# A change to a kernel

A Trainium2 kernel in Tile for eight cores. Each change is traced through the code before it is run; then its result is given, and at the end why.

## The inputs

From the reference program:

~~~python
kernel_name = 'mk_hybrid_d1_jaxref_r8_ff60ff'
~~~

The reference program's inputs, by name, type and shape, before any split over the cores:

~~~text
L0_attn_a_x: bfloat16 [8, 256, 256]
L0_attn_a_q_a_w: bfloat16 [192, 256]
L0_attn_a_q_b_w: bfloat16 [2048, 192]
L0_attn_a_kv_a_w: bfloat16 [128, 256]
L0_attn_a_kv_b_w: bfloat16 [3072, 64]
L0_attn_a_o_w: bfloat16 [256, 2048]
L0_attn_b_wq: bfloat16 [256, 16, 128]
L0_attn_b_wk: bfloat16 [256, 16, 128]
L0_attn_b_wv: bfloat16 [256, 16, 128]
L0_attn_b_wo: bfloat16 [16, 128, 256]
L0_ffn_Wg: bfloat16 [8, 256, 256]
L0_ffn_Wu: bfloat16 [8, 256, 256]
L0_ffn_Wd: bfloat16 [8, 256, 256]
L0_ffn_Wr: bfloat16 [256, 8]
L0_ffn_temperature: bfloat16 [1]
~~~

## The kernel

This version passes the check below.

~~~python
from collections import deque
import numpy as np
import ml_dtypes
from concourse import mybir
import concourse.bass as bass
F = mybir.dt.float32
B = mybir.dt.bfloat16
A = mybir.ActivationFunctionType
O = mybir.AluOpType
E = mybir.EngineType
BF = ml_dtypes.bfloat16
CENTER = 1.0 / np.e
LOWER = 0.5 - np.log(4.0 / 3.0)
def input_shard_spec():
    every = ("core_a", "core_b", "hbm")
    return {"L0_attn_a_x": (every, None, None), "L0_attn_a_o_w": (None, every)}
def _consts():
    ident = np.eye(128, dtype=np.float32)
    perm = np.zeros((128, 384), np.float32)
    for j in range(64):
        perm[j, j] = perm[j, 64 + j] = 1.0
        perm[64 + j, 128 + j] = perm[64 + j, 192 + j] = 1.0
    for i in range(32):
        for base in (256, 320):
            perm[64 + 2 * i + 1, base + 2 * i] = -1.0
            perm[64 + 2 * i, base + 2 * i + 1] = 1.0
    t = np.arange(256, dtype=np.float32)[None, :]
    tha = (1.0 / 10000.0 ** (np.arange(0, 64, 2, dtype=np.float32) / 64)).astype(np.float32)
    anga = tha[(np.arange(128) % 64) // 2][:, None] * t
    thb = np.power(np.float32(10000.0), -np.arange(64, dtype=np.float32) / 64)
    angb = thb[np.arange(128) % 64][:, None] * t
    c0 = np.concatenate([ident, perm], 1).astype(BF)
    c1 = np.concatenate([np.cos(anga), np.sin(anga), np.cos(angb), np.sin(angb), -np.sin(angb)], 1).astype(BF)
    return c0, c1
def kernel(tc, ins, outs):
    nc = tc.nc
    V, S, G, T = nc.vector, nc.scalar, nc.gpsimd, nc.tensor
    out = outs[0]
    c0, c1 = _consts()
    c0d = nc.inline_tensor(c0, name="const_perm")
    c1d = nc.inline_tensor(c1, name="const_rope")
    with tc.sbuf_pool(name="wts", bufs=1) as wp, tc.sbuf_pool(name="acts", bufs=1) as ap_, \
            tc.sbuf_pool(name="work", bufs=4) as wk, tc.sbuf_pool(name="work6", bufs=6) as wk6, tc.sbuf_pool(name="work8", bufs=10) as w8, tc.sbuf_pool(name="work2", bufs=2) as w2p, tc.sbuf_pool(name="small", bufs=4) as sm, tc.psum_pool(name="ps", bufs=8) as pp:
        def ps(shape, dt=F):
            return pp.tile(shape, dt, tag="ps", name="ps")
        def bc(ap, n):
            return ap.unsqueeze(1).to_broadcast([128, n, ap.shape[-1]])
        ow = wp.tile([128, 2, 256], B, name="ow")
        nc.gpsimd.dma_start(out=ow[:], in_=ins["L0_attn_a_o_w"].rearrange("(c p) f -> p c f", p=128))
        kvbv = wp.tile([128, 2, 64], B, name="kvbv")
        pid = nc.gpsimd.partition_id()
        mine_v = ins["L0_attn_a_kv_b_w"].rearrange("(r i j) c -> r j i c", i=2, j=192)[bass.ds(pid, 1), 64:192]
        nc.gpsimd.dma_start(out=kvbv[:], in_=mine_v.rearrange("o j i c -> (o j) i c"))
        x0 = ap_.tile([128, 2, 256], B, name="x0")
        nc.sync.dma_start(out=x0[:], in_=ins["L0_attn_a_x"][0].rearrange("(t p) e -> p t e", p=128))
        C0 = wp.tile([128, 512], B, name="C0")
        nc.scalar.dma_start(out=C0[:], in_=c0d[:, :])
        kva = wp.tile([128, 256], B, name="kva")
        nc.sync.dma_start(out=kva[:], in_=ins["L0_attn_a_kv_a_w"][:, :])
        qa = wp.tile([96, 2, 256], B, name="qa")
        nc.scalar.dma_start(out=qa[:], in_=ins["L0_attn_a_q_a_w"].rearrange("(t p) e -> p t e", p=96))
        kvb = ins["L0_attn_a_kv_b_w"].rearrange("(h j) c -> j h c", j=192)
        bd = wp.tile([128, 16, 128], B, name="bd")
        nc.scalar.dma_start(out=bd[0:64, :, 0:64], in_=kvb[0:64])
        qb = [wp.tile([128, 4, 192], B, name=f"qb{g}") for g in range(4)]
        qbv = ins["L0_attn_a_q_b_w"].rearrange("(h p) r -> p h r", p=128)
        C1 = wp.tile([128, 5, 256], B, name="C1")
        c1v = c1d[:, :].rearrange("p (a t) -> p a t", a=5)
        for g in range(4):
            nc.sync.dma_start(out=qb[g][:], in_=qbv[:, g * 4:(g + 1) * 4, :])
            if g == 0:
                nc.sync.dma_start(out=C1[:, 0:2, :], in_=c1v[:, 0:2, :])
        wr = wp.tile([128, 2, 8], B, name="wr")
        nc.sync.dma_start(out=wr[:], in_=ins["L0_ffn_Wr"].rearrange("(c p) e -> p c e", p=128))
        tmp_t = wp.tile([128, 1], B, name="tmp_t")
        nc.sync.dma_start(out=tmp_t[:], in_=ins["L0_ffn_temperature"][None, :].to_broadcast([128, 1]))
        wg = wp.tile([128, 2, 8, 256], B, name="wg")
        wu = wp.tile([128, 2, 8, 256], B, name="wu")
        wd = wp.tile([128, 2, 8, 256], B, name="wd")
        for e0 in (0, 4):
            for wt, nm in ((wg, "L0_ffn_Wg"), (wu, "L0_ffn_Wu"), (wd, "L0_ffn_Wd")):
                for c in range(2):
                    nc.sync.dma_start(out=wt[:, c, e0:e0 + 4, :],
                                      in_=ins[nm][e0:e0 + 4].rearrange("e (c p) f -> c p e f", p=128)[c])
        nc.sync.dma_start(out=C1[:, 2:5, :], in_=c1v[:, 2:5, :])
        wq = wp.tile([128, 2, 2, 16, 64], B, name="wq")
        wk_ = wp.tile([128, 2, 2, 16, 64], B, name="wk")
        wv = wp.tile([128, 2, 2048], B, name="wv")
        wo = wp.tile([128, 16, 256], B, name="wo")
        for wt, nm in ((wq, "L0_attn_b_wq"), (wk_, "L0_attn_b_wk")):
            src = ins[nm].rearrange("(c p) h (eo d) -> c p eo h d", p=128, eo=2)
            for c in range(2):
                for eo in range(2):
                    nc.sync.dma_start(out=wt[:, c, eo], in_=src[c][:, eo])
        nc.sync.dma_start(out=wv[:], in_=ins["L0_attn_b_wv"].rearrange("(c p) h d -> p c (h d)", p=128))
        nc.sync.dma_start(out=wo[:], in_=ins["L0_attn_b_wo"].rearrange("h p m -> p h m"))
        ident = C0[:, 0:128]
        perm = C0[:, 128:512]
        cosa, sina, cosb = C1[:, 0, :], C1[:, 1, :], C1[:, 2, :]
        sinpm = C1[:, 3:5, :]
        msched = tc.manual_schedule(engines={E.PE, E.Activation, E.DVE, E.Pool})
        msched.__enter__()
        wrm = wp.tile([128, 512], B, name="wrm")
        V.memset(wrm[:], 0.0)
        mhalf = wp.tile([128, 1], F, name="mhalf")
        G.memset(mhalf[:], -0.5)
        V.memset(bd[0:64, :, 64:128], 0.0)
        V.memset(bd[64:128, :, 0:64], 0.0)
        m8c = [wp.tile([128, 8], F, name=f"m8c{i}") for i in range(2)]
        for m in m8c:
            V.memset(m[:], -2.0)
        cbias = wp.tile([128, 1], F, name="cbias")
        V.memset(cbias[:], 0.5 - CENTER)
        dmy = wp.tile([128, 1], F, name="dmy")
        V.memset(dmy[:], 0.0)
        cv = ap_.tile([128, 2, 65], B, name="cv")
        vs = [ap_.tile([128, 16, 129], B, name=f"vs{t}") for t in range(2)]
        wr32 = wp.tile([128, 2, 8], F, name="wr32")
        id32 = wp.tile([128, 128], F, name="id32")
        hrtmp = wp.tile([128, 1], F, name="hrtmp")
        def preload(func):
            S.activation(sm.tile([128, 1], F, name="dmo", tag="dmo")[:], dmy[:], func)
        pw_ = ps([128, 512])
        def warm(n):
            for _ in range(n):
                T.matmul(pw_[:], lhsT=wrm[:, 0:128], rhs=wrm[:], start=True, stop=True)
        bg = deque()
        def tick(n=1):
            for _ in range(n):
                if bg:
                    bg.popleft()()
        def flush():
            while bg:
                tick()
        def ln_ops(xt, xn):
            st = sm.tile([128, 6], F, name="st", tag="st")
            mv = sm.tile([128, 2], F, name="mv", tag="mv")
            rs = sm.tile([128, 1], F, name="rs", tag="rs")
            return [
                lambda: V.bn_stats(st[:], xt),
                lambda: V.bn_aggr(mv[:], st[:]),
                lambda: (V.tensor_scalar(rs[:], mv[:, 1:2], 1e-5, None, op0=O.add),
                         G.tensor_tensor(rs[:], rs[:], mhalf[:], op=O.pow)),
                lambda: V.tensor_scalar(xn[:], xt, mv[:, 0:1], rs[:], op0=O.subtract, op1=O.mult),
            ]
        def lnT(xn, xnT, x32=None):
            pt = ps([128, 2, 128], xn.dtype)
            for c in range(2):
                T.transpose(pt[:, c, :], xn[:, c * 128:(c + 1) * 128], ident if x32 is None else id32[:])
            S.copy(xnT, pt[:])
            if x32 is not None:
                S.copy(x32, pt[:])
        def route_ops(x32, t, wb):
            def tl(nm, n=8):
                return sm.tile([128, n], F, name=nm, tag="r_" + nm)
            th, nd, m1, w0, mx, mr, fb, se = [tl(n) for n in ("th", "nd", "m1", "w0", "mx", "mr", "fb", "se")]
            tt = tl("tt", 16)
            ws, ne, S1 = [tl(n, 1) for n in ("ws", "ne", "S1")]
            w = sm.tile([128, 8], B, name="w", tag="r_w")
            def spread(e0):
                pw = ps([128, 4, 128])
                for j in range(4):
                    T.matmul(pw[:, j, :], lhsT=w[:, e0 + j:e0 + j + 1].to_broadcast([128, 128]), rhs=ident, start=True, stop=True)
                S.copy(wb[:, e0:e0 + 4, :], pw[:])
            def first():
                z = ps([128, 8])
                for c in range(2):
                    T.matmul(z[:], lhsT=x32[:, c, :], rhs=wr32[:, c, :], start=c == 0, stop=c == 1)
                S.activation(th[:], z[:], A.Tanh, scale=hrtmp[:])
            return [
                first,
                lambda: (S.activation(nd[:], th[:], A.Abs, scale=0.5, bias=cbias[:]),
                         V.tensor_scalar(m1[:], th[:], 2.0 * LOWER - 1.0, None, op0=O.is_ge)),
                lambda: (S.activation(tt[:, 0:8], nd[:], A.Tanh, scale=5.0),
                         S.activation(tt[:, 8:16], nd[:], A.Tanh, scale=0.5 / 0.3),
                         V.scalar_tensor_tensor(m1[:], th[:], 0.0, m1[:], op0=O.is_le, op1=O.mult)),
                lambda: V.tensor_scalar(tt[:], tt[:], 1.0, 0.5, op0=O.add, op1=O.mult),
                lambda: V.reciprocal(tt[:], tt[:]),
                lambda: (V.max(mx[:], tt[:, 8:16]),
                         V.scalar_tensor_tensor(w0[:], tt[:, 0:8], 1.0, m1[:], op0=O.subtract, op1=O.mult, accum_out=ws[:])),
                lambda: V.tensor_copy(m8c[t][:, 0:2], mx[:, 0:2]),
                lambda: (V.match_replace(out=mr[:], in_to_replace=m8c[t][:], in_values=tt[:, 8:16], imm_value=1.0),
                         V.tensor_scalar(ne[:], ws[:], 1e-8, None, op0=O.is_lt)),
                lambda: V.tensor_tensor(fb[:], tt[:, 8:16], mr[:], op=O.subtract),
                lambda: V.scalar_tensor_tensor(se[:], fb[:], ne[:], w0[:], op0=O.mult, op1=O.add, accum_out=S1[:]),
                lambda: V.tensor_scalar(S1[:], S1[:], 1e-8, None, op0=O.max),
                lambda: V.reciprocal(S1[:], S1[:]),
                lambda: V.tensor_scalar(w[:], se[:], S1[:], None, op0=O.mult),
            ], (lambda: spread(0), lambda: spread(4))
        def gu(xnT, e, hU, between=lambda: None):
            pg = ps([128, 2, 2, 128])
            for i, wt in enumerate((wg, wu)):
                for f in range(2):
                    for c in range(2):
                        T.matmul(pg[:, i, f, :], lhsT=wt[:, c, e, f * 128:(f + 1) * 128], rhs=xnT[:, c, :], start=c == 0, stop=c == 1)
            sg = wk6.tile([128, 2, 128], B, name="sg", tag="s1")
            S.activation(sg[:], pg[:, 0], A.Silu)
            between()
            V.tensor_tensor(hU[:], pg[:, 1], sg[:], op=O.mult)
        def weigh(en, hT, hU, wb, e):
            en.tensor_tensor(hT[:], hU[:], bc(wb[:, e, :], 2), op=O.mult)
        def down(po, hT, e):
            for f in range(2):
                T.matmul(po[:], lhsT=hT[:, f, :], rhs=wd[:, f, e, :], start=e == 0 and f == 0, stop=e == 7 and f == 1)
        def ffn_plain(xs, xo):
            for t in range(2):
                xn = w2p.tile([128, 256], F, name="xnp", tag="accP0")
                xnT = wk.tile([128, 2, 128], B, name="xnTp", tag="t1")
                x32 = w2p.tile([128, 2, 128], F, name="x32p", tag="accP1")
                wb = wk.tile([128, 8, 128], B, name="wbp", tag="wbp", bufs=1)
                for op in ln_ops(xs[t][:], xn):
                    op()
                lnT(xn, xnT[:], x32[:])
                ops, sp = route_ops(x32, t, wb)
                for op in (*ops, *sp):
                    op()
                po = ps([128, 256])
                for e in range(8):
                    hT = wk.tile([128, 2, 128], B, name="hTp", tag="t2")
                    gu(xnT, e, hT)
                    weigh(V, hT, hT, wb, e)
                    down(po, hT, e)
                V.tensor_tensor(xo[t][:], po[:], xs[t][:], op=O.add)
        def ffn(xs, xo, first, mid, pool_until, lnT1_at, z1_at, s0_at, s1_at, after=None, next_ln=None, fill=0, per=lambda n: 0 if n == 6 else 2 if n < 12 else 3):
            N = 16
            xn = [w2p.tile([128, 256], F, name="xn32", tag="xn32") for _ in range(2)]
            xnT = [w2p.tile([128, 2, 128], B, name="xnT", tag="xnTf") for _ in range(2)]
            x32 = [w2p.tile([128, 2, 128], F, name="x32", tag="x32") for _ in range(2)]
            wb = [w2p.tile([128, 8, 128], B, name="wb", tag="wb") for _ in range(2)]
            hU, hT, po = {}, {}, {}
            first(xn[0])
            lnT(xn[0], xnT[0][:], x32[0][:])
            l1 = ln_ops(xs[1][:], xn[1])
            (r0, s0), (r1, s1) = [route_ops(x32[t], t, wb[t]) for t in range(2)]
            todo_w, todo_d = deque(), deque()
            n = 0
            while n < N or todo_w or todo_d:
                if n == 1:
                    bg.extend(r0)
                if n == lnT1_at:
                    warm(fill)
                    lnT(xn[1], xnT[1][:], x32[1][:])
                if n == z1_at:
                    bg.extend(r1)
                if n == s1_at:
                    flush()
                    for f in s1:
                        f()
                if n == s0_at:
                    for f in s0:
                        f()
                nd = len(todo_d)
                for _ in range(per(n)):
                    if not todo_w or n < (s0_at if todo_w[0] < 8 else s1_at):
                        break
                    m = todo_w.popleft()
                    hT[m] = wk.tile([128, 2, 128], B, name="hT", tag="s3")
                    weigh(G if m % 2 == 0 and m < pool_until else V, hT[m], hU.pop(m), wb[m // 8], m % 8)
                    todo_d.append(m)
                mid(n, l1)
                if n < N:
                    hU[n] = w8.tile([128, 2, 128], B, name="hU", tag="s2")
                    todo_w.append(n)
                    gu(xnT[n // 8], n % 8, hU[n], lambda: tick(1))
                    if n == N - 1 and after is not None:
                        preload(after)
                for _ in range(min(per(n), nd)):
                    m = todo_d.popleft()
                    t, e = divmod(m, 8)
                    if e == 0:
                        po[t] = ps([128, 256])
                    down(po[t], hT.pop(m), e)
                    if e == 7:
                        V.tensor_tensor(xo[t][:], po[t][:], xs[t][:], op=O.add)
                        if t == 0 and next_ln is not None:
                            bg.extendleft(next_ln[::-1])
                            tick(2)
                    tick(1)
                tick(2)
                n += 1
            flush()
        warm(6)
        xnA = [w2p.tile([128, 256], B, name="xnb", tag="xnb") for t in range(2)]
        la, lb = [ln_ops(x0[:, t, :], xnA[t]) for t in range(2)]
        la[0](); lb[0](); la[1](); lb[1](); la[2](); lb[2]()
        V.tensor_copy(bd[64:128, :, 64:128], ident[64:128, 64:128].unsqueeze(1).to_broadcast([64, 16, 64]))
        la[3](); lb[3]()
        G.memset(cv[:, :, 64:65], 1.0)
        for t in range(2):
            G.memset(vs[t][:, :, 128:129], 1.0)
        qaT = wp.tile([128, 2, 256], B, name="qaT")
        kw = wp.tile([128, 2, 384], B, name="kw")
        for c in range(2):
            pk = ps([128, 384])
            T.matmul(pk[:], lhsT=kva[:, c * 128:(c + 1) * 128], rhs=perm, start=True, stop=True)
            S.copy(kw[:, c, :], pk[:])
        pt = ps([128, 2, 192], B)
        for c in range(2):
            for t in range(2):
                T.transpose(pt[:, c, t * 96:(t + 1) * 96], qa[:, t, c * 128:(c + 1) * 128], ident[0:96, 0:96])
        S.copy(qaT[:, :, 0:192], pt[:])
        S.copy(qaT[:, :, 192:256], pt[:, :, 128:192])
        wvo = wp.tile([128, 8, 256], B, name="wvo")
        def prep_wvo():
            po = ps([128, 2, 256], B)
            for i in range(2):
                for c in range(2):
                    T.transpose(po[:, i, c * 128:(c + 1) * 128], ow[:, c, i * 128:(i + 1) * 128], ident)
            owT = wp.tile([128, 2, 256], B, name="owT")
            V.tensor_copy(owT[:], po[:])
            yield
            pw = ps([128, 256])
            for i in range(2):
                T.matmul(pw[64 * i:64 * i + 64, :], lhsT=kvbv[:, i, :], rhs=owT[:, i, :], start=True, stop=True)
            wm = wp.tile([128, 256], B, name="wm")
            S.copy(wm[:], pw[:])
            with tc.collective(replica_groups=[list(range(8))], shared_outs=[wvo[:]], sems=1) as cc:
                cc.remote_dma_broadcast_einops(wvo[:], wm[:], remote_sem=cc.sems[0], repeat="R p f -> S p R f")
                cc.wait_inc(cc.sems[0], 16, acquire=[wvo[:]])
            yield
        share = prep_wvo()
        next(share)
        xnTa = ap_.tile([128, 2, 256], B, name="xnTa")
        for t in range(2):
            lnT(xnA[t], xnTa[:, :, t * 128:(t + 1) * 128])
        w2a = [wp.tile([128, 2, 4, 64], B, name=f"w2a{g}") for g in range(4)]
        w2b = [wp.tile([128, 4, 64], B, name=f"w2b{g}") for g in range(4)]
        def w2prep(*gs):
            for g in gs:
                pa = ps([128, 4, 2, 64])
                for j in range(4):
                    T.matmul(pa[:, j], lhsT=qb[g][:, j, 0:128], rhs=bd[:, 4 * g + j, :], start=True, stop=True)
                S.copy(w2a[g][:].rearrange("p k h d -> p h k d"), pa[:])
            for g in gs:
                pb = ps([128, 4, 64])
                for j in range(4):
                    for k in range(2):
                        T.matmul(pb[64 * k:64 * k + 64, j], lhsT=qb[g][:, j, 128:192], rhs=bd[:, 4 * g + j, 64 * k:64 * k + 64], start=True, stop=True)
                V.tensor_copy(w2b[g][:], pb[:])
        pq = ps([128, 2, 256])
        for m in range(2):
            for c in range(2):
                T.matmul(pq[:, m, :], lhsT=qaT[:, c, m * 128:(m + 1) * 128], rhs=xnTa[:, c, :], start=c == 0, stop=c == 1)
        xq = ap_.tile([128, 2, 256], B, name="xq")
        S.copy(xq[:], pq[:])
        w2prep(0)
        next(share)
        pkk = ps([128, 2, 256])
        pkc = ps([128, 512])
        for m in range(2):
            for c in range(2):
                T.matmul(pkk[:, m, :], lhsT=kw[:, c, (m + 1) * 128:(m + 2) * 128], rhs=xnTa[:, c, :], start=c == 0, stop=c == 1)
        for c in range(2):
            T.matmul(pkc[:, 0:256], lhsT=kw[:, c, 0:128], rhs=xnTa[:, c, :], start=c == 0, stop=c == 1)
        for t in range(2):
            for c in range(2):
                T.matmul(pkc[:, 256 + t * 64:256 + (t + 1) * 64], lhsT=xnTa[:, c, t * 128:(t + 1) * 128], rhs=kw[:, c, 0:64], start=c == 0, stop=c == 1)
        kc = ap_.tile([128, 256], B, name="kc")
        k1 = ap_.tile([128, 256], B, name="k1")
        k2 = ap_.tile([128, 256], B, name="k2")
        kt_ = ap_.tile([128, 4, 256], B, name="kt")
        V.tensor_tensor(kt_[:, 0:2, :], pkk[:], bc(cosa, 2), op=O.mult)
        V.tensor_tensor(kt_[:, 2:4, :], pkk[:], bc(sina, 2), op=O.mult)
        S.copy(kc[:], pkc[:, 0:256])
        S.copy(cv[:, :, 0:64], pkc[:, 256:384].rearrange("p (t c) -> p t c", t=2))
        V.tensor_tensor(k1[:], kt_[:, 0, :], kt_[:, 3, :], op=O.add)
        V.tensor_tensor(k2[:], kt_[:, 2, :], kt_[:, 1, :], op=O.subtract)
        pta, on, oTa, ptb, onb, oTb = [], [], [], [], [], []
        def alloc_a():
            pta[:] = [[ap_.tile([128, 2, 2, 128], B, name=f"pta{t}_{i}", tag=f"pt{8 * t + i}") for i in range(8)] for t in range(2)]
            on[:] = [ap_.tile([128, 16, 64], B, name=f"ona{t}", tag=f"on{t}") for t in range(2)]
            oTa[:] = [ap_.tile([128, 8, 128], B, name=f"oTa{t}", tag=f"oT{t}") for t in range(2)]
        def alloc_b():
            ptb[:] = [[ap_.tile([128, 4 - 2 * t, 128 * (t + 1)], B, name=f"ptb{t}_{i}", tag=f"pt{8 * t + i}") for i in range(4 + 4 * t)] for t in range(2)]
            onb[:] = [ap_.tile([128, 16, 128], B, name=f"onb{t}", tag=f"on{t}") for t in range(2)]
            oTb[:] = [ap_.tile([128, 16, 128], B, name=f"oTb{t}", tag=f"oT{t}") for t in range(2)]
        alloc_a()
        recA = ap_.tile([128, 2, 16], F, name="recA")
        qs = {}
        def a_q(*gs):
            pcr = {g: (ps([128, 2, 256]), ps([128, 2, 256])) for g in gs}
            for g in gs:
                pc, pr = pcr[g]
                for j in range(2):
                    T.matmul(pc[:, j], lhsT=w2a[g][:, 0, 2 * j:2 * j + 2, :], rhs=xq[:, 0, :], start=j == 0, stop=False)
                    T.matmul(pr[:, j], lhsT=w2a[g][:, 1, 2 * j:2 * j + 2, :], rhs=xq[:, 0, :], start=j == 0, stop=False)
            for g in gs:
                pc, pr = pcr[g]
                for j in range(2):
                    T.matmul(pc[:, j], lhsT=w2b[g][0:64, 2 * j:2 * j + 2, :], rhs=xq[0:64, 1, :], start=False, stop=j == 1)
                    T.matmul(pr[:, j], lhsT=w2b[g][64:128, 2 * j:2 * j + 2, :], rhs=xq[64:128, 1, :], start=False, stop=j == 1)
                qc = wk.tile([128, 2, 256], B, name="qc", tag="t1")
                q1 = wk.tile([128, 2, 256], B, name="q1", tag="t2")
                q2 = wk.tile([128, 2, 256], B, name="q2", tag="t3")
                S.copy(qc[:], pc[:])
                V.tensor_tensor(q1[:], pr[:], bc(cosa, 2), op=O.mult)
                V.tensor_tensor(q2[:], pr[:], bc(sina, 2), op=O.mult)
                qs[g] = (qc, q1, q2)
        def a_pt(t, h, kt):
            return pta[t][2 * (h // 4) + h % 2][:, (h % 4) // 2, kt, :]
        def a_s(t, j):
            sc = [ps([128, 2, 2, 128]) for _ in range(2)]
            for a in range(2):
                for k in range(2):
                    for n, (kk, qq) in enumerate(zip((kc, k1, k2), qs[j])):
                        for h in range(2):
                            r = slice(64 * h, 64 * h + 64)
                            T.matmul(sc[h][:, a, k, :], lhsT=kk[r, k * 128:(k + 1) * 128], rhs=qq[r, a, t * 128:(t + 1) * 128], start=n == 0, stop=n == 2)
            for h in range(2):
                S.activation(pta[t][2 * j + h][:], sc[h][:], A.Exp)
        def a_av(t, j):
            po = ps([128, 4, 65])
            for i in range(4):
                for k in range(2):
                    T.matmul(po[:, i, :], lhsT=a_pt(t, 4 * j + i, k), rhs=cv[:, k, :], start=k == 0, stop=k == 1)
            rc = recA[:, t, 4 * j:4 * j + 4]
            V.reciprocal(rc, po[:, :, 64])
            V.tensor_tensor(on[t][:, 4 * j:4 * j + 4, :], po[:, :, 0:64], rc.unsqueeze(2).to_broadcast([128, 4, 64]), op=O.mult)
        def a_T(t, p0, np_):
            pt = ps([128, np_, 128], B)
            for j in range(np_):
                p = p0 + j
                T.transpose(pt[:, j, :], on[t][:, 2 * p:2 * p + 2, :], ident)
            (V.tensor_copy if t == 0 else S.copy)(oTa[t][:, p0:p0 + np_, :], pt[:])
        po_a = {}
        def a_o(t, p0, np_, xin, xo):
            if p0 == 0:
                po_a[t] = ps([128, 256])
            for p in range(p0, p0 + np_):
                T.matmul(po_a[t][:], lhsT=oTa[t][:, p, :], rhs=wvo[:, p, :], start=p == 0, stop=p == 7)
            if p0 + np_ == 8:
                V.tensor_tensor(xo[:], po_a[t][:], xin, op=O.add)
        def xt(nm, dt=F):
            return [ap_.tile([128, 256], dt, name=f"{nm}_{t}") for t in range(2)]
        x1, x2, x3, mine = xt("x1"), xt("x2"), xt("x3"), xt("mine", B)
        def a_to(t, j):
            a_o(t, 2 * j, 2, x0[:, t, :], x1[t])
        w2prep(1)
        a_q(0)
        w2prep(2, 3)
        a_q(1)
        a_s(0, 0)
        a_q(2)
        a_s(0, 1)
        a_av(0, 0)
        a_q(3)
        a_s(0, 2)
        a_av(0, 1)
        a_T(0, 0, 2)
        a_s(0, 3)
        a_s(1, 0)
        a_av(0, 2)
        a_T(0, 2, 2)
        a_av(0, 3)
        a_to(0, 0)
        V.tensor_copy(id32[:], ident)
        V.tensor_copy(wr32[:], wr[:])
        V.reciprocal(hrtmp[:], tmp_t[:])
        V.tensor_scalar(hrtmp[:], hrtmp[:], 0.5, None, op0=O.mult)
        a_s(1, 1)
        a_T(0, 4, 2)
        a_T(0, 6, 2)
        a_s(1, 2)
        a_to(0, 1)
        a_av(1, 0)
        a_to(0, 2)
        a_s(1, 3)
        preload(A.Silu)
        a_to(0, 3)
        a_T(1, 0, 2)
        def first1(xn):
            ops = ln_ops(x1[0][:], xn)
            for f in ops[:3]:
                f()
            a_av(1, 1)
            warm(3)
            ops[3]()
            a_av(1, 2)
            a_T(1, 2, 2)
            warm(1)
        cnt = wp.tile([128, 4], F, name="cnt")
        ones = wp.tile([128, 1], F, name="ones")
        V.memset(ones[:], 1.0)
        flag = wp.tile([1, 1], mybir.dt.int32, name="flag")
        def in_range(i, r):
            n = r.shape[1]
            ge = sm.tile([128, 32], F, name="ge", tag="ge")
            V.tensor_scalar(ge[:, 0:n], r, 1e-20, None, op0=O.is_ge)
            V.scalar_tensor_tensor(ge[:, 0:n], r, 1e20, ge[:, 0:n], op0=O.is_le, op1=O.mult, accum_out=cnt[:, i:i + 1])
        def find_flag():
            pf = ps([128, 1])
            for i in range(3):
                T.matmul(pf[0:1, :], lhsT=cnt[:, i:i + 1], rhs=ones[:], start=i == 0, stop=i == 2)
            V.tensor_scalar(flag[:], pf[0:1, :], 8191.5, None, op0=O.is_lt)
        xnB = [w2p.tile([128, 256], B, name="xnb", tag="xnb") for t in range(2)]
        xnTb = [ap_.tile([128, 2, 128], B, name=f"xnTb{t}") for t in range(2)]
        lnB = ln_ops(x2[0][:], xnB[0])
        def mid1(n, l1):
            if n == 0:
                a_to(1, 0)
                a_av(1, 3)
                a_T(1, 4, 2)
            if n == 1:
                a_to(1, 1)
                a_T(1, 6, 2)
                a_to(1, 2)
            if n == 2:
                a_to(1, 3)
                for f in l1[:3]:
                    f()
            if n == 3:
                l1[3]()
            if n == 15:
                lnB[3]()
            if n == 16:
                lnT(xnB[0], xnTb[0][:])
            if n >= 16:
                b_step(next(steps))
            if n == 17:
                in_range(0, recA[:].rearrange("p a b -> p (a b)"))
        steps = iter(range(25))
        alloc_b()
        recB = ap_.tile([128, 2, 16], F, name="recB")
        qk2 = [ap_.tile([128, 2, 2, 2, 256], B, name=f"qk{i}", tag=f"big{i}") for i in range(4)]
        qk = [qk2[p // 2][:, p % 2] for p in range(8)]
        def b_qk(p, t, pool_add):
            ts = slice(t * 128, (t + 1) * 128)
            pe = ps([128, 2, 2, 128])
            for i, wt in enumerate((wq, wk_)):
                for eo in range(2):
                    for c in range(2):
                        T.matmul(pe[:, i, eo, :], lhsT=wt[:, c, eo, 2 * p:2 * p + 2, :], rhs=xnTb[t][:, c, :], start=c == 0, stop=c == 1)
            qe = wk.tile([128, 4, 128], B, name="qe", tag="t1")
            ca = wk.tile([128, 2, 2, 128], B, name="ca", tag="t2")
            sb_ = wk.tile([128, 2, 2, 128], B, name="sb_", tag="t3")
            S.copy(qe[:], pe[:].rearrange("p a b t -> p (a b) t"))
            def mul():
                V.tensor_tensor(ca[:].rearrange("p a b t -> p (a b) t"), qe[:], bc(cosb[:, ts], 4), op=O.mult)
                V.tensor_tensor(sb_[:], qe[:].rearrange("p (a b) t -> p a b t", a=2), sinpm[:, :, ts].unsqueeze(1).to_broadcast([128, 2, 2, 128]), op=O.mult)
            def add():
                (G if pool_add else V).tensor_tensor(qk[p][:, :, :, ts], ca[:], sb_[:, :, ::-1, :], op=O.add)
            return mul, add
        def b_v(t, g):
            pv = ps([128, 512])
            for c in range(2):
                T.matmul(pv[:], lhsT=xnTb[t][:, c, :], rhs=wv[:, c, g * 512:(g + 1) * 512], start=c == 0, stop=c == 1)
            S.copy(vs[t][:, 4 * g:4 * g + 4, 0:128], pv[:].rearrange("p (h d) -> p h d", h=4))
        def b_pt(t, h, kt):
            n = 8 - 4 * t
            return ptb[t][2 * (h // n) + h % 2][:, (h % n) // 2, kt * 128:(kt + 1) * 128]
        def b_s(t, j):
            np_ = 4 - 2 * t
            sc = [ps([128, np_, t + 1, 128]) for _ in range(2)]
            for a in range(np_):
                for kt in range(t + 1):
                    for eo in range(2):
                        for h in range(2):
                            r = slice(64 * h, 64 * h + 64)
                            T.matmul(sc[h][:, a, kt, :], lhsT=qk[np_ * j + a][r, 1, eo, kt * 128:(kt + 1) * 128],
                                     rhs=qk[np_ * j + a][r, 0, eo, t * 128:(t + 1) * 128], start=eo == 0, stop=eo == 1)
            for h in range(2):
                pt = ptb[t][2 * j + h]
                S.activation(pt[:], sc[h][:].rearrange("p a k q -> p a (k q)"), A.Exp, scale=1.0 / 128.0)
                dg = pt[:, :, t * 128:(t + 1) * 128]
                G.affine_select(dg, dg, pattern=[[0, np_], [1, 128]], compare_op=O.is_ge, fill=0.0, base=0, channel_multiplier=-1)
        def b_av(t, p):
            po = ps([128, 2, 129])
            for i in range(2):
                for kt in range(t + 1):
                    T.matmul(po[:, i, :], lhsT=b_pt(t, 2 * p + i, kt), rhs=vs[kt][:, 2 * p + i, :], start=kt == 0, stop=kt == t)
            rc = recB[:, t, 2 * p:2 * p + 2]
            V.reciprocal(rc, po[:, :, 128])
            return lambda: V.tensor_tensor(onb[t][:, 2 * p:2 * p + 2, :], po[:, :, 0:128], rc.unsqueeze(2).to_broadcast([128, 2, 128]), op=O.mult)
        def b_T(t, h0, nh):
            pT = ps([128, nh, 128], B)
            for j in range(nh):
                T.transpose(pT[:, j, :], onb[t][:, h0 + j, :], ident)
            S.copy(oTb[t][:, h0:h0 + nh, :], pT[:])
        po_b = {}
        def b_o(t, h0, nh):
            if h0 == 0:
                po_b[t] = ps([128, 256])
            for h in range(h0, h0 + nh):
                T.matmul(po_b[t][:], lhsT=oTb[t][:, h, :], rhs=wo[:, h, :], start=h == 0, stop=h == 15)
            if h0 + nh == 16:
                V.tensor_tensor(x3[t][:], po_b[t][:], x2[t][:], op=O.add)
        adds = deque()
        def b_step(n):
            late = []
            if n == 7:
                flush()
                lnT(xnB[1], xnTb[1][:])
            if n < 16:
                mul, add = b_qk(n % 8, n // 8, n % 2 == 0)
            for t in range(2):
                m = n - 8 * t
                if t == 0:
                    if m in (6, 10):
                        b_s(0, (m - 6) // 4)
                    for p in {8: (0,), 9: (1,), 10: (2,), 11: (3,), 12: (4, 5), 13: (6, 7)}.get(m, ()):
                        late.append(b_av(0, p))
                else:
                    if 4 <= m <= 10 and m % 2 == 0:
                        b_s(t, (m - 4) // 2)
                    if 6 <= m <= 13:
                        late.append(b_av(t, m - 6))
                if m in ((10, 12, 13, 14) if t == 0 else (9, 11, 13, 14)):
                    b_T(t, 4 * {9: 0, 10: 0, 11: 1, 12: 1, 13: 2, 14: 3}[m], 4)
                if m in ((11, 13, 14, 15) if t == 0 else (10, 12, 14, 15)):
                    b_o(t, 4 * {10: 0, 11: 0, 12: 1, 13: 1, 14: 2, 15: 3}[m], 4)
            if n < 16 and n % 2 == 1:
                b_v(n // 8, (n % 8) // 2)
            tick(1)
            if adds:
                adds.popleft()()
            if n < 16:
                mul()
                adds.append(add)
            for f in late:
                f()
            tick(1)
        ffn(x1, x2, first1, mid1, 8, 7, 8, 8, 14, A.Exp, lnB[:3], per=lambda n: 4 if n < 11 else 3)
        bg.extend(ln_ops(x2[1][:], xnB[1]))
        for n in range(next(steps), 17):
            b_step(n)
        def first2(xn):
            ops = ln_ops(x3[0][:], xn)
            for f in ops[:3]:
                f()
            b_step(17)
            ops[3]()
            b_step(18)
            preload(A.Silu)
            b_step(19)
        def mid2(n, l1):
            if n < 5:
                b_step(20 + n)
            if n == 2:
                in_range(1, recB[:, 0, :])
            if n == 4:
                for f in l1[:3]:
                    f()
            if n == 5:
                l1[3]()
            if n == 6:
                in_range(2, recB[:, 1, :])
            if n == 9:
                find_flag()
        def softmax_T(sc, dst, t, scale, causal):
            sf = w2p.tile([128, 256], F, name="sf", tag="es")
            V.tensor_scalar(sf[:], sc, scale, None, op0=O.mult)
            if causal:
                G.affine_select(sf[:], sf[:], pattern=[[-1, 256]], compare_op=O.is_ge, fill=-1e30, base=t * 128, channel_multiplier=1)
            nm = sm.tile([128, 1], F, name="nm", tag="st")
            V.tensor_reduce(nm[:], sf[:], axis=mybir.AxisListType.X, op=O.max)
            V.tensor_scalar(nm[:], nm[:], -1.0, None, op0=O.mult)
            pe = w2p.tile([128, 256], B, name="pe", tag="xnb")
            S.activation(pe[:], sf[:], A.Exp, bias=nm[:])
            for k in range(2):
                if dst(k) is not None:
                    pt = ps([128, 128], B)
                    T.transpose(pt[:], pe[:, k * 128:(k + 1) * 128], ident)
                    V.tensor_copy(dst(k), pt[:])
        def with_max():
            alloc_a()
            for h16 in range(16):
                j, a, h = h16 // 4, (h16 % 4) // 2, h16 % 2
                if h16 % 4 == 0:
                    a_q(j)
                r = slice(64 * h, 64 * h + 64)
                for t in range(2):
                    sc = ps([128, 256])
                    for n, (kk, qq) in enumerate(zip((kc, k1, k2), qs[j])):
                        T.matmul(sc[:], lhsT=qq[r, a, t * 128:(t + 1) * 128], rhs=kk[r, :], start=n == 0, stop=n == 2)
                    softmax_T(sc[:], lambda k: a_pt(t, h16, k), t, 1.0, False)
            for t in range(2):
                for j in range(4):
                    a_av(t, j)
                a_T(t, 0, 4)
                a_T(t, 4, 4)
                for j in range(4):
                    a_to(t, j)
            ffn_plain(x1, x2)
            alloc_b()
            xnB = [w2p.tile([128, 256], B, name="xnb", tag="xnb") for t in range(2)]
            for t in range(2):
                for op in ln_ops(x2[t][:], xnB[t]):
                    op()
                lnT(xnB[t], xnTb[t][:])
                for p in range(8):
                    mul, add = b_qk(p, t, False)
                    mul()
                    add()
                for g in range(4):
                    b_v(t, g)
            for h in range(16):
                p, r = h // 2, slice(64 * (h % 2), 64 * (h % 2) + 64)
                for t in range(2):
                    ts = slice(t * 128, (t + 1) * 128)
                    sc = ps([128, 256])
                    for eo in range(2):
                        T.matmul(sc[:], lhsT=qk[p][r, 0, eo, ts], rhs=qk[p][r, 1, eo, :], start=eo == 0, stop=eo == 1)
                    softmax_T(sc[:], lambda k: b_pt(t, h, k) if k <= t else None, t, 1.0 / 128.0, True)
            for t in range(2):
                for p in range(8):
                    b_av(t, p)()
                b_T(t, 0, 8)
                b_T(t, 8, 8)
                b_o(t, 0, 8)
                b_o(t, 8, 8)
        ffn(x3, mine, first2, mid2, 8, 8, 8, 6, 13, fill=2)
        msched.__exit__(None, None, None)
        rv = nc.values_load(flag[0:1, 0:1], engines=[E.PE, E.Activation, E.DVE, E.Pool, E.SP], min_val=0, max_val=1)
        with tc.If(rv != 0, preferred_fallthrough_block=False):
            with tc.For_i(0, 1, iteration_sync="reg_based"):
                with_max()
                ffn_plain(x3, mine)
        every = [ap_.tile([128, 8, 256], B, name=f"every{t}", tag=f"big{t}") for t in range(2)]
        parts = [(0, slice(0, 128)), (1, slice(0, 64)), (1, slice(64, 128))]
        with tc.collective(replica_groups=[list(range(8))], shared_outs=[every[0][:], every[1][:]], sems=3) as cc:
            for i, (t, p) in enumerate(parts):
                cc.remote_dma_broadcast_einops(every[t][p], mine[t][p], remote_sem=cc.sems[i], repeat="R p f -> S p R f")
            for i, (t, p) in enumerate(parts):
                cc.wait_inc(cc.sems[i], 16, acquire=[every[t][p]])
        for t, p in parts:
            nc.sync.dma_start(out=out.rearrange("r (t p) e -> t p r e", p=128)[t][p], in_=every[t][p])
~~~

## The check

Each version is built for the chip and then run in the instruction-level simulator with its race detector on. The run must end, and the outputs must be finite and agree with the reference within bounds. A version can fail by a data race, a semaphore race, a deadlock, NaN or inf, wrong values, a read of memory that it has not written, or a refusal by the build. The simulator fills memory that was never written with NaN and refuses most reads of bytes that still belong to an earlier tile. Tile gives a tile its slot at its first write; tiles of one tag take their slots in the order in which the code first writes them, while other ready work may be reordered; a deadlock over slots is found when the kernel is built.

## Change 1, to the kernel above

~~~diff
--- before.py
+++ after.py
@@ -510,13 +510,14 @@
                     f()
             if n == 3:
                 l1[3]()
+            if n == 13:
+                lnB[3]()
             if n == 15:
-                lnB[3]()
-            if n == 16:
                 lnT(xnB[0], xnTb[0][:])
-            if n >= 16:
+            if n >= 15:
                 b_step(next(steps))
             if n == 17:
+                preload(A.Exp)
                 in_range(0, recA[:].rearrange("p a b -> p (a b)"))
         steps = iter(range(25))
         alloc_b()
@@ -619,7 +620,7 @@
             for f in late:
                 f()
             tick(1)
-        ffn(x1, x2, first1, mid1, 8, 7, 8, 8, 14, A.Exp, lnB[:3], per=lambda n: 4 if n < 11 else 3)
+        ffn(x1, x2, first1, mid1, 8, 7, 8, 8, 13, None, lnB[:3], per=lambda n: 4 if n < 11 else 3)
         bg.extend(ln_ops(x2[1][:], xnB[1]))
         for n in range(next(steps), 17):
             b_step(n)
~~~

### Trace

1. Hunks in order.
- `mid1`: `lnB[3]()` moves from n=15 to n=13 (writes `xnB[0]`, tag `xnb`). `lnT(xnB[0], xnTb[0][:])` moves from 16 to 15 (one `ps` tile). `b_step(next(steps))` starts at 15, not 16 (tags t1, t2, t3, `ps`, `big0`). `preload(A.Exp)` is added at n=17 (tag `dmo`).
- `ffn` call: `s1_at` 14→13, `after` A.Exp→None.

2. Does the loop still reach n=17, where `in_range` and `preload` stand? `per` is 4 below 11, then 3.
- n=8: weigh 0–3; nd=0, no down.
- n=9: weigh 4–7, down 0–3.
- n=10: `todo_w[0]` is 8 and 10<13, so break; down 4–7.
- n=11, 12: nothing to weigh.
- n=13: weigh 8, 9, 10; nd=0.
- n=14: weigh 11, 12, 13; nd=3, down 8–10.
- n=15: only 14 is queued, weigh it; down 11–13.
- n=16: weigh 15; nd=1, down 14.
- n=17: nd=1, down 15, `x2[1]` is written; the loop ends at 18.

At the test for n=17 `todo_d` holds 15, so `mid1(17)` runs and fills `cnt` column 0.

3. Is `x2[0]` normalised before `lnB[3]` at n=13? The down of m=7 at n=10 runs `V.tensor_tensor(xo[t][:], ...)`, then `bg.extendleft(next_ln[::-1])`, which puts lnB[0] leftmost. `tick(2)` runs lnB[0] and lnB[1]; the following `tick(1)` runs lnB[2], which writes `rs` on Vector and then on Pool. All three are issued at n=10, and Tile orders the Pool write before the Vector read of `rs[:]`. Closed, with three iterations to spare.

4. Is routing of token tile 1 complete before its spread at n=13? r1 has 13 operations, queued at n=8, when r0 is finished (three ticks per iteration from n=1). n=8 gives 3 ticks, n=9 gives 1+4+2=7, n=10 gives 1 in `gu`, then 1 each after m=4 and m=5: 13. Even otherwise, `flush()` precedes `for f in s1`. `w` is therefore written before `spread` reads it, and `wb[1]` before the first weigh of m=8, which comes later in the same iteration.

5. Slots of `hT` (tag `s3`, 4 buffers): at n=14, tiles 8–10 live and 11–13 are requested. Can the Vector queue stop for good? Weigh 12 waits for down 8. On the PE, down 8 stands after `gu(14)`, whose matmuls need `xnT[1]`, weights and a PSUM slot. The Vector reads that free earlier `pg` tiles stand before weigh 11, and the multiply of `gu(14)` is not needed by down 8. So PE proceeds, frees 8 and then 9, and Vector continues. At n=15 tiles 11–13 plus 14 make four. No cycle.

6. `hU` has 10 buffers. Tile 8 to tile 12 wait until n=13, where 8, 9 and 10 are weighed before 13 is added: at most five of the second token tile. The earlier threshold shortens this queue.

7. PSUM, 8 slots: `pw_` lives on for later `warm`, `po[1]` is held from n=14 to n=17. At n=15 the new order is transpose tile, `pe` of `b_qk(0,0)`, `pg` of expert 15, then downs. Transposes and `pe` are emptied by `S.copy`, and `pg` by Silu and the Vector multiply, each issued beside its producer. At n=16 `b_v` adds one, also copied at once. Can `po[1]` be disturbed by `start=True` in another group? The Trainium skill's PSUM page makes `first_mm` clear a bank by quadrant; PSUM tiles here are padded to a bank each, so the clear stays in its own bank.

8. b_step(0) at n=15 reads `xnTb[0]`, written by `lnT` just above it under that name, from `xnB[0]` of n=13. Steps 0, 1, 2 run at n=15, 16, 17. `range(next(steps), 17)` begins at 3, so no step is skipped or repeated. `b_step(7)` needs `xnB[1]`: its four operations enter `bg` after `ffn`, steps 3 and 4 tick them, and step 7 also flushes.

9. Tags t1–t3 have 4 buffers; `ca` and `sb_` of a step are consumed by the add issued in the next step. Pool's weighs end at m=6, so the add is not blocked. `big0` gets its first writes from these adds; nothing earlier in the main path holds that tag.

10. `preload(A.Exp)`: `dmy` was memset, and its output is never read. Silu last runs in `gu(15)` at n=15. With `after=None` the guard skips the old preload; by the ScalarE page the compiler's pass places table loads, so position affects time only.

11. Forecast: no fault found. The riskiest access is the earlier b_step(0) reading `xnTb[0]` at n=15; it is closed by `lnB[3]()` at n=13 after the lnB[:3] ticks of n=10. The version should pass.

Verdict before the run: it passes the check (chance of passing: 93 in 100).

### Result

The version passed the check.

## Why change 1 passed

A near version deadlocked:

~~~text
concourse.bass_interp.DeadlockException: Deadlock detected!
Tile hT_1238 (needed by I-1239, InstTensorTensor from kernel.py::201) is waiting for a slot of tag 's3' of pool 'work' (bufs=4); all of that tag's slots are held by hT_1217, hT_1219, hT_1221, hT_1236.
If the tiles on a line above must be live at the same time, raise bufs= for their tag or give some of them another tag.
Core 0, ins I-1241, InstTensorTensor from kernel.py::201 deadlocked waiting for instruction I-1239, InstTensorTensor from kernel.py::201 to start in instruction I-1241
[cut]
~~~

From that version to this one:

~~~diff
--- before.py
+++ after.py
@@ -511,5 +511,5 @@
             if n == 3:
                 l1[3]()
-            if n == 15:
+            if n == 13:
                 lnB[3]()
             if n == 15:
@@ -518,4 +518,5 @@
                 b_step(next(steps))
             if n == 17:
+                preload(A.Exp)
                 in_range(0, recA[:].rearrange("p a b -> p (a b)"))
         steps = iter(range(25))
@@ -620,5 +621,5 @@
                 f()
             tick(1)
-        ffn(x1, x2, first1, mid1, 8, 7, 8, 8, 14, A.Exp, lnB[:3], per=lambda n: 4 if n < 11 else 3)
+        ffn(x1, x2, first1, mid1, 8, 7, 8, 8, 13, None, lnB[:3], per=lambda n: 4 if n < 11 else 3)
         bg.extend(ln_ops(x2[1][:], xnB[1]))
         for n in range(next(steps), 17):
~~~

The place most likely to break is tag `s3` with 4 buffers, beside the PE transposes of `lnT(xnB[0], xnTb[0][:])`.

In the near version `s1_at` is 14, so tiles 8, 9, 10 are weighed at n=14 and 11, 12, 13 at n=15. That fits the message's four holders and a fifth `hT_1238`: tile 12 needs the slot that down 8 frees. `lnB[3]()` stood at n=15, behind those weighs on Vector. `lnT`, also at n=15, needs `xnB[0]` from it and stands before down 8 on PE. So Vector waits for PE and PE for Vector. The printed message shows only the slot end and the queue wait; the PE end is read from the code.

Here `lnB[3]()` runs at n=13, after weighs 8 to 10, none needing an occupied slot, so the transposes at n=15 have their input. With `s1_at` 13, the weigh of tile 12 stalls at n=14, where only `gu(14)` precedes down 8 on PE. At n=15 only tile 14 is weighed. Either edit alone seems to break the cycle; not run.

The starting kernel had `lnB[3]()` at 15 but `lnT` at 16, after downs 8 to 10. The deciding rule comes from the code's order under `manual_schedule` and the message.

The trace in hindsight. The forecast was right. Step 5 decided it: it put the stall of weigh 12 at n=14 and found that only `gu(14)` stands before down 8 on PE. Step 8 took `xnB[0]` from n=13. The trace never joined the two into the risk that the near version shows, `lnT` on PE waiting for `lnB[3]()` behind a stalled weigh, so its account is incomplete. The recounts hold: 13 routing operations end at n=10, downs 8 to 10 fall at n=14, and the loop ends at 18. The pass settles the slot and PSUM doubts of steps 5 and 7 for this build, those over slots already when the kernel is built, and nothing about the chip.

To carry over. When a consumer on PE is moved earlier in a software pipeline with in-order queues, check that its Vector producer does not stand behind an instruction waiting for a pool slot that only a later PE instruction frees.
